# A change to a kernel

A Trainium2 kernel in raw Bass. Each change is traced through the code before it is run; then its result is given, and at the end why.

## The inputs

From the reference program:

~~~python
kernel_name = 'mk_gnn_resnorm_d4_gnn_r8_d2a9d0'
~~~

The reference program's inputs, by name, type and shape:

~~~text
x: float32 [512, 512]
src: int32 [16384]
dst: int32 [16384]
edge_weight: float32 [16384]
L0_gnn_Wqkv: float32 [1536, 512]
L0_gnn_bqkv: float32 [1536]
L0_gnn_Wo: float32 [512, 512]
L0_gnn_bo: float32 [512]
L0_gnn_W1: float32 [512, 512]
L0_gnn_b1: float32 [512]
L0_gnn_g1: float32 [512]
L0_gnn_beta1: float32 [512]
L0_gnn_g2: float32 [512]
L0_gnn_beta2: float32 [512]
L1_gnn_wc: float32 [512, 512]
L1_gnn_wn: float32 [512, 512]
L1_gnn_bias: float32 [512]
L2_gnn_Wq: float32 [512, 512]
L2_gnn_bq: float32 [512]
L2_gnn_Wk: float32 [512, 512]
L2_gnn_bk: float32 [512]
L2_gnn_Wv: float32 [512, 512]
L2_gnn_bv: float32 [512]
L2_gnn_Wo: float32 [512, 512]
L2_gnn_bo: float32 [512]
L2_gnn_W1: float32 [512, 1024]
L2_gnn_b1: float32 [1024]
L2_gnn_W2: float32 [1024, 512]
L2_gnn_b2: float32 [512]
L2_gnn_g1: float32 [512]
L2_gnn_be1: float32 [512]
L2_gnn_g2: float32 [512]
L2_gnn_be2: float32 [512]
L3_gnn_W: float32 [512, 1024]
L3_gnn_b: float32 [512]
~~~

## The kernel

This version passes the check below. Parts that the changes do not touch are left out, as marked.

~~~python
import concourse.bass as bass
from concourse import mybir
from contextlib import ExitStack
FP32 = mybir.dt.float32
BF16 = mybir.dt.bfloat16
FP16 = mybir.dt.float16
I32 = mybir.dt.int32
ALU = mybir.AluOpType
ACT = mybir.ActivationFunctionType
AX = mybir.AxisListType
P = 128
N = 512
D = 512
NB = N // P
H = 8
HD = D // H
E_ = 16384
NT = E_ // P
NG = NT // 2
WIN = 32
NWIN = N // WIN
GI = 4
NI = NG // GI
NEG = -1000000000.0
# ... lines 25 to 30 stand in the diff
        order.append(((stage,) + tuple(index), engine))
    for b in range(NB):
        add("QT", (b,), "A")
# ... lines 34 to 50 stand in the diff
    for b in range(NB):
        add("WO", (b,), "D")
# ... lines 53 to 67 left out
    for b in range(NB):
        add("KT2", (b,), "A")
    for b in range(NB):
# ... lines 71 to 79 stand in the diff
        add("WO2", (b,), "D")
    for b in range(NB):
# ... lines 82 to 98 left out
EMPTIED = {}
for _k, (_name, _engine) in enumerate(ORDER):
    EMPTIED[_name] = (_engine, 1 + sum(e == _engine for _, e in ORDER[:_k]))
VECTORS_0 = ["bv0", "bo0", "b10", "g10", "be10", "g20", "be20"]
VECTORS_2 = ["bv2", "bo2", "b22", "g12", "be12", "g22", "be22"]
def gnn_program(nc, a, out):
    ctx = ExitStack()
    with ctx:
        def sb(name, shape, dt=FP32):
            return ctx.enter_context(nc.sbuf_tensor(name, shape, dt))
        def sem(name):
            return ctx.enter_context(nc.semaphore(name))
        key_dram = nc.dram_tensor("key_scratch", [NT, P], FP32, kind="Internal").ap()
        X = sb("X", [P, NB, D])
        XT = sb("XT", [P, NB, N])
        HH = sb("HH", [P, NB, D])
        RB = sb("RB", [P, NB, D])
        QB = sb("QB", [P, NB, N])
        KB = sb("KB", [P, NB, N])
        VB = sb("VB", [P, NB, D])
        WA = sb("WA", [P, 3, NB, D])
        WB = sb("WB", [P, NB, D])
        WC = sb("WC", [P, NB, D])
# ... lines 122 to 136 stand in the diff
        ident = sb("ident", [P, P])
        ones_row = sb("ones_row", [1, P])
# ... lines 139 to 143 left out
        nmax = sb("nmax", [P, H * NB])
# ... lines 145 to 153 left out
        row = sb("row", [1, 4 * P])
        hf = HH[:, :, :].rearrange("p b n -> p (b n)")
# ... lines 156 to 175 stand in the diff
        ring = bank[4:8]
        group_bank = [bank[i][:, 0:NB * 2 * WIN].rearrange("p (b k n) -> p b k n", b=NB, k=2) for i in range(2)]
        loads = {}
        def load_sem(name):
            loads[name] = sem("ld_" + name)
            return loads[name]
        ring_full = sem("ring_full")
        act_emptied = sem("act_emptied")
        dve_emptied = sem("dve_emptied")
# ... lines 185 to 193 left out
        zeroed = sem("zeroed")
        diag_set = sem("diag_set")
        compared = sem("compared")
        flags_done = sem("flags_done")
# ... lines 198 to 203 left out
        group_folded = sem("group_folded")
        group_added = sem("group_added")
        bias_built = sem("bias_built")
        count_built = sem("count_built")
# ... lines 208 to 213 stand in the diff
        out_taken = sem("out_taken")
        stats_ready = sem("stats_ready")
# ... lines 216 to 220 left out
        centered = sem("centered")
        soft_exp = sem("soft_exp")
        soft_sum = sem("soft_sum")
# ... lines 224 to 230 stand in the diff
            eng.wait_ge(act_emptied if engine == "A" else dve_emptied, count)
        def wait_full(eng, name):
            eng.wait_ge(ring_full, POS[name] + 1)
        def bank_of(name):
            return ring[POS[name] % R]
        def blocks(w):
            return w.rearrange("(k p) n -> p k n", p=P)
# ... lines 238 to 242 left out
        slot = {v: i for i, v in enumerate(VECTORS_0)} | {v: i for i, v in enumerate(VECTORS_2)} | \
            {"bias1": 7, "b3": 8}
        @block.sync
        def _(sp):
            def load(name, dst, src):
                sp.dma_start(dst, src).then_inc(loads[name], 16)
# ... lines 249 to 256 left out
            sp.wait_ge(key_ready, 1)
            sp.dma_start(key_dram, nat[:, 3, :]).then_inc(key_stored, 16)
            load("wk0", WA[:, 1, :, :], blocks(a["wqkv0"][:, D:2 * D]))
            sp.wait_ge(key_stored, 16)
            flat = key_dram.rearrange("t e -> (t e)")
            for c in range(4):
                load(f"key{c}", G[:, c * 4096:(c + 1) * 4096], flat[c * 4096:(c + 1) * 4096].partition_broadcast(P))
# ... lines 264 to 294 stand in the diff
            sp.wait_ge(out_stored, 16 * NB)
        @block.gpsimd
        def _(pool):
            steps = [0]
            def link(ins):
                steps[0] += 1
                ins.then_inc(pool_step, 1)
                pool.wait_ge(pool_step, steps[0])
# ... lines 303 to 305 left out
            pool.memset(ones_row[:, :], 1.0).then_inc(consts, 1)
# ... lines 307 to 314 left out
            pool.memset(A_SD[:, :, :], 0.0).then_inc(zeroed, 1)
            link(pool.memset(W_SD[:, :, :], NEG))
# ... lines 317 to 331 stand in the diff
                with pool.Fori(0, NI) as i:
                    for q in range(GI):
# ... lines 334 to 341 left out
            pool.engine_nop().then_inc(count_built, 1)
            def resid(out_, x_, vector):
                pool.tensor_tensor(out_, x_, vec[:, slot[vector], :], ALU.add).then_inc(resid_ready, 1)
            pool.wait_ge(bias_built, 1)
            pool.wait_ge(loads["x"], 16)
            pool.wait_ge(loads["bo0"], 16)
            pool.wait_ge(loads["be20"], 16)
# ... lines 349 to 356 stand in the diff
                pool.wait_ge(h_ready, b + 1)
                resid(RB[:, b, :], HH[:, b, :], "b10")
            pool.wait_ge(loads["bias1"], 16)
            for b in range(NB):
                pool.wait_ge(x_ready, b + 1)
                resid(RB[:, b, :], X[:, b, :], "bias1")
            pool.wait_ge(loads["bo2"], 16)
# ... lines 364 to 378 stand in the diff
                resid(VB[:, b, :], X[:, b, :], "be22")
            pool.wait_ge(loads["b22"], 16)
# ... lines 381 to 387 left out
        def _(act):
            act.wait_ge(loads["col"], 16)
            act.activation(q0s[:, 0, :], col[:, 0, :], ACT.Copy, scale=SCALE).then_inc(act_step, 1)
            act.activation(q0s[:, 1, :], col[:, 2, :], ACT.Copy, scale=SCALE).then_inc(act_step, 1)
            act.wait_ge(act_step, 2)
            def evac(name, dst, bias=None, scale=1.0, func=ACT.Identity, src=None):
                wait_full(act, name)
                src = bank_of(name)[:, :] if src is None else src(bank_of(name))
                if bias is None:
                    ins = act.activation(dst, src, ACT.Copy, scale=scale)
                else:
                    ins = act.activation(dst, src, func, bias=bias, scale=scale)
                ins.then_inc(act_emptied, 1)
            def turned(name, dst, b):
                evac(name, dst[:, :, b * P:(b + 1) * P], src=lambda t: t[:, :].rearrange("p (k n) -> p k n", k=NB))
            n_std = [0]
            def std():
                act.wait_ge(stats_ready, n_std[0] + 1)
                k = n_std[0] % 2
                act.activation(sd[:, k, :], mv[:, k, 1:2], ACT.Sqrt, bias=eps[:, :]).then_inc(std_ready, 1)
                n_std[0] += 1
            for b in range(NB):
# ... lines 410 to 415 stand in the diff
                act.activation(cnt_g[:, q % 2, :, :], group_bank[q % 2][:, :, 0, :], ACT.Copy).then_inc(count_ready, 1)
            act.wait_ge(base_ready, 1)
# ... lines 418 to 422 left out
            with act.Else():
                with act.Fori(0, NWIN) as w:
                    with act.Fori(0, NI) as i:
                        for q in range(GI):
                            take_counts(w * NG + i * GI + q, q)
            for b in range(NB):
# ... lines 429 to 436 stand in the diff
            for h in range(H):
                for b in range(NB):
                    if h + 1 < H:
                        exp0(h + 1, b)
# ... lines 441 to 447 stand in the diff
                std()
                turned(("HT", b), XT, b)
# ... lines 450 to 458 left out
            for b in range(NB):
                turned(("X2T", b), XT, b)
            for b in range(NB):
# ... lines 462 to 479 stand in the diff
            for b in range(NB):
                turned(("OT2", b), XT, b)
# ... lines 482 to 495 left out
        def _(dve):
            steps = [0]
            def link(ins):
                steps[0] += 1
                ins.then_inc(dve_step, 1)
                dve.wait_ge(dve_step, steps[0])
# ... lines 502 to 506 left out
            dve.scalar_tensor_tensor(out=nat[:, 3, :], in0=nat[:, 1, :], scalar=float(N), in1=nat[:, 0, :],
                                     op0=ALU.mult, op1=ALU.add).then_inc(key_ready, 1)
            dve.tensor_reduce(mm[:, 0:1], nat[:, 1, :], AX.X, ALU.min).then_inc(tile_ranges, 1)
            dve.tensor_reduce(mm[:, 1:2], nat[:, 1, :], AX.X, ALU.max).then_inc(tile_ranges, 1)
# ... lines 511 to 518 left out
            link(dve.tensor_reduce(base_row[:, NG:NG + 1], row[:, 3 * P:3 * P + NG], AX.X, ALU.max))
            dve.tensor_scalar(wide_i[:, :], base_row[:, NG:NG + 1], float(WIN - 1), None,
# ... lines 521 to 572 stand in the diff
                for j in range(2):
                    ins = dve.tensor_scalar(oh[:, pair, j, :], iota_n[:, :], srcT[:, bass.ds(t + j, 1)], None,
# ... lines 575 to 613 stand in the diff
            link_sem = sem("dve_link")
            count = [0]
            def link(ins):
                count[0] += 1
                ins.then_inc(link_sem, 1)
                dve.wait_ge(link_sem, count[0])
            for b in range(NB):
# ... lines 621 to 645 stand in the diff
                    dve.wait_ge(count_built, 1)
                    dve.tensor_reduce(cnt_s[:, :], A_SD[:, :, :], AX.X, ALU.add).then_inc(degree_ready, 1)
                    wait_emptied(dve, ("AD", NB - 1))
                    dve.tensor_reduce(cnt_d[:, :], A_DS[:, :, :], AX.X, ALU.add).then_inc(degree_ready, 1)
# ... lines 650 to 653 left out
            dve.wait_ge(exp_done, H * NB)
            link(dve.reciprocal(rsum[:, :], psum_of[:, :]))
            by_row = rsum[:, :].rearrange("p (h b) -> p b h", b=NB)
            for b in range(NB):
                dve.wait_ge(out_full, b + 1)
# ... lines 659 to 706 left out
            dve.wait_ge(loads["bv2"], 16)
            for b in range(NB):
# ... lines 709 to 741 stand in the diff
                dve.wait_ge(resid_ready, 4 * NB + b + 1)
                take(("WO2", b), HH[:, b, :], RB[:, b, :])
                norm_affine(HH[:, b, :], HH[:, b, :], "g12", vec[:, slot["be12"], :], None).then_inc(h_ready, 1)
# ... lines 745 to 756 left out
        def _(pe):
            def claim(name):
                k = POS[name]
                if k >= R:
                    wait_emptied(pe, ORDER[k - R][0])
                return bank_of(name)
            def product(name, lhs, rhs_, n_k=NB):
                t = claim(name)
                for k in range(n_k):
                    last = nc.tensor.matmul(t[:, :], lhs(k), rhs_(k), start=(k == 0), stop=(k == n_k - 1))
                last.then_inc(ring_full, 1)
            def turn(name, block_of):
                t = claim(name)
                for k in range(NB):
                    last = nc.tensor.transpose(t[:, k * P:(k + 1) * P], block_of(k), ident[:, :])
                last.then_inc(ring_full, 1)
            def cols(t, k, b):
                return t[:, k, b * P:(b + 1) * P]
            pe.wait_ge(consts, 6)
            pe.wait_ge(tile_ranges, 2)
            for k in range(2):
                last = nc.tensor.matmul(bank[3][0:1, k * P:(k + 1) * P], mm[:, k:k + 1], ident[:, :], start=True,
                                        stop=True)
            last.then_inc(ranges_turned, 1)
            pe.wait_ge(loads["ew"], 16)
            for k in range(4):
                last = nc.tensor.transpose(bank[2][:, k * P:(k + 1) * P], nat[:, k, :], ident[:, :])
            last.then_inc(edges_turned, 1)
# ... lines 785 to 787 left out
            pe.wait_ge(loads["xT"], 16)
            pe.wait_ge(loads["wq0"], 16)
            for b in range(NB):
                product(("QT", b), lambda k: cols(WA[:, 0, :, :], k, b), lambda k: XT[:, k, :])
            pe.wait_ge(loads["wk0"], 16)
# ... lines 793 to 800 stand in the diff
                pe.wait_ge(group_folded, g + 1)
                pe.wait_ge(group_added, g + 1)
# ... lines 803 to 809 stand in the diff
                        last = nc.tensor.matmul(gb[:, b, 1, :], src1, rhs[:, s, t, 3, :], start=False,
                                                stop=(j == 1))
                last.then_inc(group_full, 1)
# ... lines 813 to 819 left out
            with pe.Else():
                with pe.Fori(0, NWIN) as w:
                    with pe.Fori(0, NI // 2) as ii:
# ... lines 823 to 856 stand in the diff
                if h < H - 1:
                    last.then_inc(head_done, 1)
            pe.wait_ge(out_full, NB)
            pe.nop().then_inc(head_done, 1)
            for b in range(NB):
                pe.wait_ge(out_taken, b + 1)
                turn(("OT", b), lambda k: cols(HH, b, k))
            pe.wait_ge(loads["wo0"], 16)
# ... lines 865 to 867 left out
            pe.wait_ge(loads["w10"], 16)
# ... lines 869 to 875 left out
            pe.wait_ge(loads["wcn"], 32)
# ... lines 877 to 887 left out
            for b in range(NB):
                pe.wait_ge(x_ready, NB + b + 1)
                turn(("X2T", b), lambda k: cols(X, b, k))
# ... lines 891 to 932 stand in the diff
            pe.wait_ge(loads["wo2"], 16)
# ... lines 934 to 940 left out
            pe.wait_ge(loads["w12a"], 16)
            pe.wait_ge(loads["w12b"], 16)
            for f in range(2 * NB):
                w1 = WC if f < NB else W_SD
                product(("FT", f), lambda k: cols(w1, k, f % NB), lambda k: XT[:, k, :])
# ... lines 946 to 952 stand in the diff
                    pe.wait_ge(x_ready, 2 * NB + b + 1)
# ... lines 954 to 966 stand in the diff
           L2_gnn_W2, L2_gnn_b2, L2_gnn_g1, L2_gnn_be1, L2_gnn_g2, L2_gnn_be2, L3_gnn_W, L3_gnn_b):
# ... lines 968 to 970 left out
    def turned(w):
        return np.ascontiguousarray(np.asarray(w).T)
# ... lines 973 to 993 left out
~~~

## The check

Each version is built for the chip and then run in the instruction-level simulator with its race detector on. The run must end, and the outputs must be finite and agree with the reference within bounds. A version can fail by a data race, a semaphore race, a deadlock, NaN or inf, wrong values, a read of memory that it has not written, or a refusal by the build. The simulator fills memory that was never written with NaN and refuses most reads of bytes that still belong to an earlier tile.

## Change 1, to the kernel above

~~~diff
--- before.py
+++ after.py
@@ -25,6 +25,9 @@
 EPS = 1e-05
 SCALE = HD ** -0.5
 R = 4
+NU = 2 * NB
+UN = N // 2
+UNIT_HEADS = [0, 2, 4, 6, 1, 3, 5, 7]
 def ring_order():
     order = []
     def add(stage, index, engine):
@@ -34,17 +37,16 @@
     for b in range(NB):
         add("KT", (b,), "A")
     for b in range(NB):
-        add("V", (b,), "D")
-    for b in range(NB):
-        add("BD", (b,), "D")
-    for b in range(NB):
-        add("AD", (b,), "A")
-    for b in range(NB):
-        add("S", (0, b), "D")
+        add("V", (b,), "A")
     for h in range(H):
         for b in range(NB):
-            if h + 1 < H:
-                add("S", (h + 1, b), "D")
+            add("S", (h, b), "A")
+    for b in range(NB):
+        add("BD", (b,), "D")
+    for b in range(NB):
+        add("AD", (b,), "A")
+    for h in range(H):
+        for b in range(NB):
             add("PT", (h, b), "AD"[b % 2])
     for b in range(NB):
         add("OT", (b,), "A")
@@ -71,9 +73,9 @@
         add("QT2", (b,), "A")
     for b in range(NB):
         add("V2", (b,), "D")
-    for m in range(NB):
-        for h in range(H):
-            add("ST", (m, h), "A")
+    for u in range(NU):
+        for p in range(H // 2):
+            add("ST", (u, p), "A")
     for b in range(NB):
         add("OT2", (b,), "A")
     for b in range(NB):
@@ -122,15 +124,18 @@
         A_SD = sb("A_SD", [P, NB, N])
         W_SD = sb("W_SD", [P, NB, N])
         G = sb("G", [P, E_])
-        probs = G[:, 0:8 * N].rearrange("p (b n) -> p b n", b=8)
-        probsT = G[:, 4096:8192].rearrange("p (s m n) -> p s m n", s=2, m=NB)
+        probs = G[:, :].rearrange("p (k n) -> p k n", n=N)
+        wqkv2 = G[:, 0:6144].rearrange("p (w k n) -> p w k n", w=3, k=NB)
         wcn = G[:, 8192:12288].rearrange("p (w k n) -> p w k n", w=2, k=NB)
-        A_DS = G[:, 12288:14336].rearrange("p (k n) -> p k n", k=NB)
-        B_DS = G[:, 14336:16384].rearrange("p (k n) -> p k n", k=NB)
-        sT = G[:, 0:8192].rearrange("p (s h n) -> p s h n", s=2, h=H)
-        max_tree = G[:, 8192:10240].rearrange("p (h n) -> p h n", h=4)
-        sum_tree = G[:, 10240:12288].rearrange("p (h n) -> p h n", h=4)
+        w22 = G[:, 12288:16384].rearrange("p (k n) -> p k n", k=2 * NB)
+        sT = G[:, 0:8192].rearrange("p (s h n) -> p s h n", s=4, h=H)
+        max_tree = G[:, 8192:9216].rearrange("p (h n) -> p h n", h=4)
+        sum_tree = G[:, 9216:11264].rearrange("p (s h n) -> p s h n", s=2, h=4)
+        share = G[:, 11264:11520]
         FT = G[:, 0:4096].rearrange("p (f n) -> p f n", f=2 * NB)
+        A_DS = WA[:, 0, :, :]
+        B_DS = WA[:, 1, :, :]
+        probsT = [XT, WA[:, 2, :, :]]
         vec = sb("vec", [P, 9, D])
         col = sb("col", [P, 6, NB])
         q0s = sb("q0s", [P, 2, NB])
@@ -156,20 +161,20 @@
         src_i = hf[:, 0:128].bitcast(I32)
         dst_i = hf[:, 128:256].bitcast(I32)
         nat = hf[:, 256:768].rearrange("p (k e) -> p k e", k=4)
-        tr = sb("tr", [P, 4, NT + 2])
+        tr = sb("tr", [P, 4, NT + 4])
         srcT, dstT, ewT, keyT = (tr[:, k, :] for k in range(4))
         later_mask = hf[:, 768:1024]
-        junk = hf[:, 1024:1280].bitcast(BF16).rearrange("p (s e) -> p s e", s=2)
-        later = hf[:, 1280:1408]
-        dstrel = hf[:, 1408:1536]
-        w_rest = hf[:, 1536:1664]
-        parts = hf[:, 1664:1856].bitcast(BF16).rearrange("p (t k) -> p t k", k=3)
-        iota_w = hf[:, 1856:1872].bitcast(FP16)
-        mm = hf[:, 1872:1874]
-        base_bc = hf[:, 1874:1874 + NG]
+        later = hf[:, 1024:1152]
+        w_rest = hf[:, 1152:1280]
+        dstrel = hf[:, 1280:1280 + NT + 2 * GI]
+        parts = hf[:, 1416:1416 + 3 * (NT + 2 * GI) // 2].bitcast(BF16).rearrange("p (t k) -> p t k", k=3)
+        iota_w = hf[:, 1620:1636].bitcast(FP16)
+        mm = hf[:, 1636:1638]
+        base_bc = hf[:, 1638:1638 + NG]
         rf = RB[:, :, :].rearrange("p b n -> p (b n)")
-        oh = rf[:, 0:1024].bitcast(BF16).rearrange("p (g t n) -> p g t n", g=2, t=2)
+        junk = rf[:, 0:1024].bitcast(BF16).rearrange("p (s e) -> p s e", s=2 * GI)
         rhs = rf[:, 1024:2048].bitcast(BF16).rearrange("p (s t k n) -> p s t k n", s=2, t=2 * GI, k=4)
+        oh = X[:, :, :].rearrange("p b n -> p (b n)").bitcast(BF16).rearrange("p (g t n) -> p g t n", g=4, t=2)
         iota_n = sb("iota_n", [P, N], FP16)
         cnt_g = sb("cnt_g", [P, 2, NB, WIN])
         bank = [ctx.enter_context(nc.psum_tensor(f"bank{i}", [P, 512], FP32)) for i in range(8)]
@@ -208,6 +213,7 @@
         dve_step = sem("dve_step")
         act_step = sem("act_step")
         pool_step = sem("pool_step")
+        row_max = sem("row_max")
         exp_done = sem("exp_done")
         out_full = sem("out_full")
         head_done = sem("head_done")
@@ -224,7 +230,7 @@
         soft_ready = sem("soft_ready")
         notadj_ready = sem("notadj_ready")
         out_stored = sem("out_stored")
-        NADJ = sb("NADJ", [P, N])
+        NADJ = sb("NADJ", [P, 2, UN])
         block = ctx.enter_context(nc.Block())
         def wait_emptied(eng, name):
             engine, count = EMPTIED[name]
@@ -264,31 +270,29 @@
                 if c == 0:
                     load("wv0", WA[:, 2, :, :], blocks(a["wqkv0"][:, 2 * D:3 * D]))
                     load("bv0", vec[:, slot["bv0"], :], a["bqkv0"][2 * D:3 * D].partition_broadcast(P))
-            load("x", X[:, :, :], blocks(a["x"]))
             load("wo0", WB[:, :, :], blocks(a["wo0"]))
             load("w10", WC[:, :, :], blocks(a["w10"]))
             for v in VECTORS_0[1:] + ["bias1", "b3"]:
                 load_vector(v)
-            sp.wait_ge(flags_done, 1)
-            sp.dma_start(wcn[:, 0, :, :], blocks(a["wc"])).then_inc(loads["wcn"], 16)
-            sp.dma_start(wcn[:, 1, :, :], blocks(a["wn"])).then_inc(loads["wcn"], 16)
-            wait_full(sp, ("V", NB - 1))
-            for k, w in enumerate(("wq2", "wk2", "wv2")):
-                sp.dma_start(WA[:, k, :, :], blocks(a[w])).then_inc(loads["wqkv2"], 16)
+            sp.wait_ge(bias_built, 1)
+            load("x", X[:, :, :], blocks(a["x"]))
             wait_full(sp, ("BD", NB - 1))
             load("w12b", W_SD[:, :, :], blocks(a["w12"][:, D:2 * D]))
+            wait_full(sp, ("PT", H - 1, NB - 1))
+            sp.dma_start(wcn[:, 1, :, :], blocks(a["wn"])).then_inc(loads["wcn"], 16)
+            sp.dma_start(wcn[:, 0, :, :], blocks(a["wc"])).then_inc(loads["wcn"], 16)
+            for k, w in enumerate(("wq2", "wk2", "wv2")):
+                sp.dma_start(wqkv2[:, k, :, :], blocks(a[w])).then_inc(loads["wqkv2"], 16)
             wait_full(sp, ("WO", NB - 1))
             load("wo2", WB[:, :, :], blocks(a["wo2"]))
+            load("w3a", WA[:, 1, :, :], blocks(a["w3"][0:D, :]))
+            load("w3b", WA[:, 2, :, :], blocks(a["w3"][D:2 * D, :]))
+            load("w22", w22, a["w22"].rearrange("(k p) n -> p k n", p=P))
             wait_full(sp, ("W1", NB - 1))
             load("w12a", WC[:, :, :], blocks(a["w12"][:, 0:D]))
             sp.wait_ge(x_ready, NB)
             for v in VECTORS_2:
                 load_vector(v)
-            wait_full(sp, ("V2", NB - 1))
-            load("w22", WA[:, 0:2, :, :], a["w22"].rearrange("(g k p) n -> p g k n", p=P, k=NB))
-            load("w3a", WA[:, 2, :, :], blocks(a["w3"][0:D, :]))
-            wait_full(sp, ("WO2", NB - 1))
-            load("w3b", WB[:, :, :], blocks(a["w3"][D:2 * D, :]))
             for b in range(NB):
                 sp.wait_ge(h_ready, 2 * NB + b + 1)
                 sp.dma_start(out[b * P:(b + 1) * P, :], HH[:, b, :]).then_inc(out_stored, 16)
@@ -317,15 +321,17 @@
             for b in range(NB):
                 pool.affine_select(out=W_SD[:, b, :], in_=W_SD[:, b, :], compare_op=ALU.not_equal, fill=0.0,
                                    base=b * P, pattern=[[-1, N]], channel_multiplier=1).then_inc(diag_set, 1)
+            for ap_ in (dstrel[:, NT:NT + 2 * GI], parts[:, NT:NT + 2 * GI, :]):
+                pool.memset(ap_, 0.0).then_inc(zeroed, 1)
             pool.iota(window_i[:, :], pattern=[[WIN, NWIN]], base=0, channel_multiplier=0).then_inc(zeroed, 1)
-            pool.memset(tr[:, :, NT:NT + 2], 0.0).then_inc(zeroed, 1)
+            pool.memset(tr[:, :, NT:NT + 4], 0.0).then_inc(zeroed, 1)
             def add_counts(g, q, base):
                 pool.wait_ge(count_ready, g + 1)
                 pool.wait_ge(group_added, g + 2)
                 win = A_SD[:, :, bass.ds(base, WIN)]
                 pool.tensor_tensor(win, win, cnt_g[:, q % 2, :, :], ALU.add).then_inc(group_added, 1)
             pool.wait_ge(base_ready, 1)
-            pool.wait_ge(zeroed, 3)
+            pool.wait_ge(zeroed, 5)
             pool.engine_nop().then_inc(group_added, 2)
             wide = pool.value_load(wide_i[0:1, 0:1], min_val=0, max_val=1)
             with pool.If(wide < 1):
@@ -349,8 +355,6 @@
             for b in range(NB):
                 resid(RB[:, b, :], X[:, b, :], "bo0")
             for b in range(NB):
-                if b == 0:
-                    pool.wait_ge(head_done, H)
                 resid(QB[:, b, :], X[:, b, :], "be20")
             pool.wait_ge(loads["b10"], 16)
             for b in range(NB):
@@ -364,15 +368,14 @@
             for b in range(NB):
                 pool.wait_ge(x_ready, NB + b + 1)
                 resid(RB[:, b, :], X[:, b, :], "bo2")
-            for m in range(NB):
-                pool.wait_ge(soft_exp, m + 1)
-                if m:
-                    pool.wait_ge(soft_ready, m)
-                s = sT[:, m % 2, :, :]
-                link(pool.tensor_tensor(sum_tree[:, :, :], s[:, 0:4, :], s[:, 4:8, :], ALU.add))
-                link(pool.tensor_tensor(sum_tree[:, 0:2, :], sum_tree[:, 0:2, :], sum_tree[:, 2:4, :], ALU.add))
-                pool.tensor_tensor(sum_tree[:, 0, :], sum_tree[:, 0, :], sum_tree[:, 1, :],
-                                   ALU.add).then_inc(soft_sum, 1)
+            for u in range(NU):
+                pool.wait_ge(soft_exp, u + 1)
+                if u >= 2:
+                    pool.wait_ge(soft_ready, u - 1)
+                e, t = sT[:, u % 4, :, :], sum_tree[:, u % 2, :, :]
+                link(pool.tensor_tensor(t, e[:, 0:4, :], e[:, 4:8, :], ALU.add))
+                link(pool.tensor_tensor(t[:, 0:2, :], t[:, 0:2, :], t[:, 2:4, :], ALU.add))
+                pool.tensor_tensor(t[:, 0, :], t[:, 0, :], t[:, 1, :], ALU.add).then_inc(soft_sum, 1)
             pool.wait_ge(loads["be22"], 16)
             pool.wait_ge(out_full, 2 * NB)
             for b in range(NB):
@@ -410,6 +413,14 @@
                 evac(("QT", b), QB[:, b, :], bias=q0s[:, 0, b:b + 1], scale=SCALE)
             for b in range(NB):
                 evac(("KT", b), KB[:, b, :], bias=col[:, 1, b:b + 1])
+            for b in range(NB):
+                evac(("V", b), VB[:, b, :])
+            for h in range(H):
+                for b in range(NB):
+                    k = h * NB + b
+                    if k % 8 == 0:
+                        act.wait_ge(compared, 2 * GI + (k // 8 + 1) * (NT // 4))
+                    evac(("S", h, b), probs[:, k, :])
             def take_counts(g, q):
                 act.wait_ge(group_full, g + 1)
                 act.wait_ge(group_added, g + 1)
@@ -429,8 +440,8 @@
                 evac(("AD", b), A_DS[:, b, :])
             def exp0(h, b):
                 k = h * NB + b
-                act.wait_ge(dve_emptied, EMPTIED[("S", h, b)][1])
-                act.activation(probs[:, k % 8, :], probs[:, k % 8, :], ACT.Exp, bias=nmax[:, k:k + 1], scale=-1.0,
+                act.wait_ge(row_max, k + 1)
+                act.activation(probs[:, k, :], probs[:, k, :], ACT.Exp, bias=nmax[:, k:k + 1], scale=-1.0,
                                accum_out=psum_of[:, k:k + 1]).then_inc(exp_done, 1)
             for b in range(NB):
                 exp0(0, b)
@@ -441,7 +452,7 @@
                     if b % 2 == 0:
                         if b == 0 and h >= 2:
                             act.wait_ge(head_done, h - 1)
-                        turned(("PT", h, b), probsT[:, h % 2, :, :], b)
+                        turned(("PT", h, b), probsT[h % 2], b)
             for b in range(NB):
                 turned(("OT", b), XT, b)
             for b in range(NB):
@@ -462,18 +473,17 @@
                 evac(("KT2", b), KB[:, b, :], bias=col[:, 3, b:b + 1])
             for b in range(NB):
                 evac(("QT2", b), QB[:, b, :], bias=q0s[:, 1, b:b + 1], scale=SCALE)
-            def exp2(m):
-                s = sT[:, m % 2, :, :]
-                act.wait_ge(centered, m + 1)
-                act.activation(s, s, ACT.Exp).then_inc(soft_exp, 1)
-            for m in range(NB):
-                for h in range(H):
-                    if m >= 2 and h == 0:
-                        act.wait_ge(head_done, H + m - 1)
-                    evac(("ST", m, h), sT[:, m % 2, h, :])
-                if m:
-                    exp2(m - 1)
-            exp2(NB - 1)
+            def exp2(u):
+                act.wait_ge(centered, u + 1)
+                act.activation(sT[:, u % 4, :, :], sT[:, u % 4, :, :], ACT.Exp).then_inc(soft_exp, 1)
+            for u in range(NU):
+                if u >= 4:
+                    act.wait_ge(head_done, H + u - 3)
+                for p in range(H // 2):
+                    evac(("ST", u, p), sT[:, u % 4, 2 * p:2 * p + 2, :].rearrange("p h n -> p (h n)"))
+                if u:
+                    exp2(u - 1)
+            exp2(NU - 1)
             for b in range(NB):
                 act.wait_ge(out_full, NB + b + 1)
                 act.activation(HH[:, b, :], bank[b][:, :], ACT.Copy).then_inc(out_taken, 1)
@@ -521,52 +531,45 @@
                               ALU.is_gt).then_inc(base_ready, 1)
             dve.wait_ge(edges_turned, 1)
             link(dve.tensor_copy(tr[:, :, 0:NT], bank[2][:, :].rearrange("p (k t) -> p k t", k=4)))
-            link(dve.tensor_copy(parts[:, :, 0], ewT[:, 0:NT]))
-            link(dve.tensor_tensor(w_rest, ewT[:, 0:NT], parts[:, :, 0], ALU.subtract))
-            link(dve.tensor_copy(parts[:, :, 1], w_rest))
-            link(dve.tensor_tensor(w_rest, w_rest, parts[:, :, 1], ALU.subtract))
-            link(dve.tensor_copy(parts[:, :, 2], w_rest))
+            link(dve.tensor_copy(parts[:, 0:NT, 0], ewT[:, 0:NT]))
+            link(dve.tensor_tensor(w_rest, ewT[:, 0:NT], parts[:, 0:NT, 0], ALU.subtract))
+            link(dve.tensor_copy(parts[:, 0:NT, 1], w_rest))
+            link(dve.tensor_tensor(w_rest, w_rest, parts[:, 0:NT, 1], ALU.subtract))
+            link(dve.tensor_copy(parts[:, 0:NT, 2], w_rest))
             dve.wait_ge(base_spread, 1)
             link(dve.tensor_copy(base_bc, bank[3][:, 2 * P:2 * P + NG]))
             dve.wait_ge(consts, 6)
-            dve.engine_nop().then_inc(compared, 2)
+            dve.engine_nop().then_inc(compared, 2 * GI)
             for c in range(4):
                 dve.wait_ge(loads[f"key{c}"], 16)
                 with dve.Fori(0, NI // 4) as i:
-                    for q in range(GI):
-                        t = i * (2 * GI) + (c * (NT // 4) + 2 * q)
-                        for j, width in ((0, 2 * P), (1, P)):
-                            dve.wait_ge(compared, t + (j + 1))
-                            dve.scalar_tensor_tensor(
-                                out=junk[:, j, 0:width], in0=G[:, bass.ds(t * P + j * P, width)],
-                                scalar=keyT[:, bass.ds(t + j, 1)], in1=later_mask[:, 0:width],
-                                op0=ALU.is_equal, op1=ALU.mult, accum_out=later[:, bass.ds(t + j, 1)]).then_inc(compared, 1)
-            dve.wait_ge(compared, NT + 2)
+                    t0 = i * (2 * GI) + c * (NT // 4)
+                    dve.wait_ge(compared, t0 + 2 * GI)
+                    for j in range(2 * GI):
+                        width = P * (2 - j % 2)
+                        dve.scalar_tensor_tensor(
+                            out=junk[:, j, 0:width], in0=G[:, bass.ds((t0 + j) * P, width)],
+                            scalar=keyT[:, bass.ds(t0 + j, 1)], in1=later_mask[:, 0:width],
+                            op0=ALU.is_equal, op1=ALU.mult,
+                            accum_out=later[:, bass.ds(t0 + j, 1)]).then_inc(compared, 1)
+            dve.wait_ge(compared, NT + 2 * GI)
             link(dve.tensor_scalar(later, later, 0.0, None, ALU.is_equal))
-            dve.tensor_tensor(parts, parts, later.rearrange("p (t k) -> p t k", k=1).broadcast_to([P, NT, 3]),
+            now = parts[:, 0:NT, :]
+            dve.tensor_tensor(now, now, later.rearrange("p (t k) -> p t k", k=1).broadcast_to([P, NT, 3]),
                               ALU.mult).then_inc(flags_done, 1)
             dve.wait_ge(flags_done, 1)
-            dve.wait_ge(loads["bv0"], 16)
-            for b in range(NB):
-                wait_full(dve, ("V", b))
-                dve.tensor_tensor(VB[:, b, :], bank_of(("V", b))[:, :], vec[:, slot["bv0"], :],
-                                  ALU.add).then_inc(dve_emptied, 1)
             dve.wait_ge(diag_set, NB)
-            dve.wait_ge(zeroed, 3)
+            dve.wait_ge(zeroed, 5)
             dve.engine_nop().then_inc(group_folded, 2)
-            def build_rhs(turn, slot_, i):
-                t0 = i * 2 * GI
-                if turn is not None:
-                    dve.wait_ge(group_folded, turn * GI + 2)
-                eq = rhs[:, slot_, :, 0, :]
-                rel = dstrel[:, bass.ds(t0, 2 * GI)].rearrange("p (t k) -> p t k", k=1)
-                dve.tensor_tensor(eq, iota_w.rearrange("p (k n) -> p k n", k=1).broadcast_to([P, 2 * GI, WIN]),
-                                  rel.broadcast_to([P, 2 * GI, WIN]), ALU.is_equal).then_inc(rhs_part, 1)
-                return eq
-            def scale_rhs(slot_, i):
+            def build_rhs(slot_, i, count):
                 t0 = i * 2 * GI
                 eq = rhs[:, slot_, :, 0:1, :]
+                rel = dstrel[:, bass.ds(t0, 2 * GI)].rearrange("p (t k) -> p t k", k=1)
                 w = parts[:, bass.ds(t0, 2 * GI), :].rearrange("p t (k n) -> p t k n", n=1)
+                dve.tensor_tensor(rhs[:, slot_, :, 0, :],
+                                  iota_w.rearrange("p (k n) -> p k n", k=1).broadcast_to([P, 2 * GI, WIN]),
+                                  rel.broadcast_to([P, 2 * GI, WIN]), ALU.is_equal).then_inc(rhs_part, 1)
+                dve.wait_ge(rhs_part, count)
                 dve.tensor_tensor(rhs[:, slot_, :, 1:4, :], eq.broadcast_to([P, 2 * GI, 3, WIN]),
                                   w.broadcast_to([P, 2 * GI, 3, WIN]), ALU.mult).then_inc(rhs_ready, 1)
             def onehots(t, pair):
@@ -575,39 +578,39 @@
                                             ALU.is_equal)
                 ins.then_inc(onehot_ready, 1)
             def sweep(g0, r0, base_of):
+                build_rhs(0, 0, r0 + 1)
                 onehots(0, 0)
+                onehots(2, 1)
                 with dve.Fori(0, NI // 2) as ii:
                     for s in range(2):
                         i = ii * 2 + s
-                        turn = r0 + i
-                        build_rhs(turn, s, i)
-                        dve.wait_ge(rhs_part, turn + 1)
-                        scale_rhs(s, i)
                         for q in range(GI):
                             g = i * GI + q
+                            if q == 1:
+                                build_rhs(1 - s, i + 1, r0 + (i + 2))
                             base = base_of(g)
                             win = W_SD[:, :, bass.ds(base, WIN)]
+                            onehots(g * 2 + 4, (q + 2) % 4)
                             dve.wait_ge(count_ready, g0 + g + 1)
                             dve.scalar_tensor_tensor(out=win, in0=cnt_g[:, q % 2, :, :], scalar=0.0, in1=win,
                                                      op0=ALU.is_equal, op1=ALU.mult).then_inc(bias_cleared, 1)
-                            onehots(g * 2 + 2, (q + 1) % 2)
                             dve.wait_ge(bias_cleared, g0 + g + 1)
                             dve.tensor_tensor(win, win, group_bank[q % 2][:, :, 1, :],
                                               ALU.add).then_inc(group_folded, 1)
                             dve.wait_ge(group_folded, g0 + g + 3)
             wide = dve.value_load(wide_i[0:1, 0:1], min_val=0, max_val=1)
             with dve.If(wide < 1):
-                dve.tensor_tensor(dstrel.rearrange("p (g j) -> p g j", j=2),
+                dve.tensor_tensor(dstrel[:, 0:NT].rearrange("p (g j) -> p g j", j=2),
                                   dstT[:, 0:NT].rearrange("p (g j) -> p g j", j=2),
                                   base_bc.rearrange("p (g j) -> p g j", j=1).broadcast_to([P, NG, 2]),
                                   ALU.subtract).then_inc(dve_step, 1)
                 dve.wait_ge(dve_step, steps[0] + 1)
                 sweep(0, 0, lambda g: dve.value_load(base_i[0:1, bass.ds(g, 1)], min_val=0, max_val=N - WIN))
             with dve.Else():
-                dve.tensor_copy(dstrel, dstT[:, 0:NT]).then_inc(dve_step, 1)
+                dve.tensor_copy(dstrel[:, 0:NT], dstT[:, 0:NT]).then_inc(dve_step, 1)
                 dve.wait_ge(dve_step, steps[0] + 1)
                 with dve.Fori(0, NWIN) as w:
-                    sweep(w * NG, w * NI, lambda g: w * WIN)
+                    sweep(w * NG, w * (NI + 1), lambda g: w * WIN)
                     dve.tensor_scalar(dstrel, dstrel, float(WIN), None, ALU.subtract).then_inc(dve_step, 1)
                     dve.wait_ge(dve_step, w + (steps[0] + 2))
             dve.engine_nop().then_inc(bias_built, 1)
@@ -621,25 +624,23 @@
                 wait_full(dve, ("BD", b))
                 dve.tensor_copy(B_DS[:, b, :], bank_of(("BD", b))[:, :]).then_inc(dve_emptied, 1)
             dve.wait_ge(dve_emptied, EMPTIED[("BD", NB - 1)][1])
-            def scores(h, b):
+            def row_least(h, b):
                 k = h * NB + b
-                if k >= 8:
-                    wait_full(dve, ("PT", (k - 8) // NB, (k - 8) % NB))
-                wait_full(dve, ("S", h, b))
-                dve.tensor_tensor_reduce(out=probs[:, k % 8, :], in0=bank_of(("S", h, b))[:, :], in1=B_DS[:, b, :],
+                dve.tensor_tensor_reduce(out=probs[:, k, :], in0=probs[:, k, :], in1=B_DS[:, b, :],
                                          scale=-1.0, scalar=3.0e38, op0=ALU.add, op1=ALU.min,
-                                         accum_out=nmax[:, k:k + 1]).then_inc(dve_emptied, 1)
-            for b in range(NB):
-                scores(0, b)
+                                         accum_out=nmax[:, k:k + 1]).then_inc(row_max, 1)
+            wait_emptied(dve, ("S", H - 1, NB - 1))
+            for b in range(NB):
+                row_least(0, b)
             for h in range(H):
                 for b in range(NB):
                     if h + 1 < H:
-                        scores(h + 1, b)
+                        row_least(h + 1, b)
                     if b % 2:
                         if b == 1 and h >= 2:
                             dve.wait_ge(head_done, h - 1)
                         wait_full(dve, ("PT", h, b))
-                        dve.tensor_copy(probsT[:, h % 2, :, b * P:(b + 1) * P],
+                        dve.tensor_copy(probsT[h % 2][:, :, b * P:(b + 1) * P],
                                         bank_of(("PT", h, b))[:, :].rearrange("p (k n) -> p k n", k=NB)
                                         ).then_inc(dve_emptied, 1)
                 if h == 1:
@@ -709,33 +710,35 @@
                 wait_full(dve, ("V2", b))
                 dve.tensor_tensor(VB[:, b, :], bank_of(("V2", b))[:, :], vec[:, slot["bv2"], :],
                                   ALU.add).then_inc(dve_emptied, 1)
-            def center(m):
-                s = sT[:, m % 2, :, :]
-                if m:
-                    dve.wait_ge(centered, m)
-                wait_emptied(dve, ("ST", m, H - 1))
-                link(dve.tensor_tensor(max_tree[:, :, :], s[:, 0:4, :], s[:, 4:8, :], ALU.max))
+            def center(u):
+                x = sT[:, u % 4, :, :]
+                if u:
+                    dve.wait_ge(centered, u)
+                wait_emptied(dve, ("ST", u, H // 2 - 1))
+                link(dve.tensor_tensor(max_tree[:, :, :], x[:, 0:4, :], x[:, 4:8, :], ALU.max))
                 link(dve.tensor_tensor(max_tree[:, 0:2, :], max_tree[:, 0:2, :], max_tree[:, 2:4, :], ALU.max))
                 link(dve.tensor_tensor(max_tree[:, 0, :], max_tree[:, 0, :], max_tree[:, 1, :], ALU.max))
-                dve.tensor_tensor(s, s, max_tree[:, 0:1, :].broadcast_to([P, H, N]),
+                dve.tensor_tensor(x, x, max_tree[:, 0:1, :].broadcast_to([P, H, UN]),
                                   ALU.subtract).then_inc(centered, 1)
-            def weigh(m):
-                s = sT[:, m % 2, :, :]
-                dve.wait_ge(soft_sum, m + 1)
-                link(dve.reciprocal(max_tree[:, 1, :], sum_tree[:, 0, :]))
-                link(dve.scalar_tensor_tensor(out=max_tree[:, 1, :], in0=A_DS[:, m, :], scalar=0.0,
-                                              in1=max_tree[:, 1, :], op0=ALU.is_gt, op1=ALU.mult))
-                if m:
-                    dve.wait_ge(head_done, H + m)
-                dve.tensor_scalar(NADJ[:, :], A_DS[:, m, :], 0.0, 1.0 / H, ALU.is_equal,
+            def weigh(u):
+                e = sT[:, u % 4, :, :]
+                edges = A_DS[:, u // 2, u % 2 * UN:(u % 2 + 1) * UN]
+                if u >= 2:
+                    dve.wait_ge(head_done, H + u - 1)
+                dve.tensor_scalar(NADJ[:, u % 2, :], edges, 0.0, 1.0 / H, ALU.is_equal,
                                   ALU.mult).then_inc(notadj_ready, 1)
-                dve.tensor_tensor(s, s, max_tree[:, 1:2, :].broadcast_to([P, H, N]), ALU.mult).then_inc(soft_ready, 1)
-                dve.wait_ge(soft_ready, m + 1)
-            for m in range(NB):
-                center(m)
-                if m:
-                    weigh(m - 1)
-            weigh(NB - 1)
+                dve.wait_ge(soft_sum, u + 1)
+                link(dve.reciprocal(share, sum_tree[:, u % 2, 0, :]))
+                link(dve.scalar_tensor_tensor(out=share, in0=edges, scalar=0.0, in1=share, op0=ALU.is_gt,
+                                              op1=ALU.mult))
+                dve.tensor_tensor(e, e, share.rearrange("p (h n) -> p h n", h=1).broadcast_to([P, H, UN]),
+                                  ALU.mult).then_inc(soft_ready, 1)
+                dve.wait_ge(soft_ready, u + 1)
+            for u in range(NU + 2):
+                if u < NU:
+                    center(u)
+                if u >= 2:
+                    weigh(u - 2)
             for v in ("g12", "be12", "g22"):
                 dve.wait_ge(loads[v], 16)
             for b in range(NB):
@@ -793,8 +796,19 @@
             for b in range(NB):
                 product(("KT", b), lambda k: cols(WA[:, 1, :, :], k, b), lambda k: XT[:, k, :])
             pe.wait_ge(loads["wv0"], 16)
-            for b in range(NB):
-                product(("V", b), lambda k: cols(XT, k, b), lambda k: WA[:, 2, k, :])
+            pe.wait_ge(loads["bv0"], 16)
+            for b in range(NB):
+                t = claim(("V", b))
+                nc.tensor.matmul(t[:, :], ones_row[:, :], vec[0:1, slot["bv0"], :], start=True, stop=False)
+                for k in range(NB):
+                    last = nc.tensor.matmul(t[:, :], cols(XT, k, b), WA[:, 2, k, :], start=False, stop=(k == NB - 1))
+                last.then_inc(ring_full, 1)
+            wait_emptied(pe, ("KT", NB - 1))
+            for h in range(H):
+                r = slice((h % 2) * HD, (h % 2 + 1) * HD)
+                for b in range(NB):
+                    nc.tensor.matmul(claim(("S", h, b))[:, :], QB[r, h // 2, b * P:(b + 1) * P], KB[r, h // 2, :],
+                                     start=True, stop=True).then_inc(ring_full, 1)
             def group(g, oh_count, turn_count, q, s):
                 pe.wait_ge(onehot_ready, oh_count)
                 pe.wait_ge(rhs_ready, turn_count)
@@ -803,7 +817,7 @@
                 gb = group_bank[q % 2]
                 for b in range(NB):
                     for j in range(2):
-                        src1 = oh[:, q % 2, j, b * P:(b + 1) * P]
+                        src1 = oh[:, q, j, b * P:(b + 1) * P]
                         t = 2 * q + j
                         nc.tensor.matmul(gb[:, b, :, :], src1, rhs[:, s, t, 0:2, :], start=(j == 0), stop=False)
                         nc.tensor.matmul(gb[:, b, 1, :], src1, rhs[:, s, t, 2, :], start=False, stop=False)
@@ -823,34 +837,24 @@
                         for s in range(2):
                             i = ii * 2 + s
                             for q in range(GI):
-                                group(w * NG + i * GI + q, w * (NG + 1) + i * GI + (q + 1), w * NI + i + 1, q, s)
+                                group(w * NG + i * GI + q, w * (NG + 2) + i * GI + (q + 1), w * (NI + 1) + i + 1, q, s)
             pe.wait_ge(bias_built, 1)
             for b in range(NB):
                 turn(("BD", b), lambda k: cols(W_SD, k, b))
             pe.wait_ge(count_built, 1)
             for b in range(NB):
                 turn(("AD", b), lambda k: cols(A_SD, k, b))
-            wait_emptied(pe, ("KT", NB - 1))
-            def score(h, b):
-                r = slice((h % 2) * HD, (h % 2 + 1) * HD)
-                t = claim(("S", h, b))
-                nc.tensor.matmul(t[:, :], QB[r, h // 2, b * P:(b + 1) * P], KB[r, h // 2, :], start=True,
-                                 stop=True).then_inc(ring_full, 1)
-            for b in range(NB):
-                score(0, b)
             wait_emptied(pe, ("V", NB - 1))
             for h in range(H):
                 for b in range(NB):
-                    if h + 1 < H:
-                        score(h + 1, b)
                     pe.wait_ge(exp_done, h * NB + b + 1)
-                    turn(("PT", h, b), lambda k: cols(probs, (h * NB + b) % 8, k))
+                    turn(("PT", h, b), lambda k: cols(probs, h * NB + b, k))
                 wait_emptied(pe, ("PT", h, NB - 2))
                 wait_emptied(pe, ("PT", h, NB - 1))
                 for b in range(NB):
                     for m in range(NB):
                         last = nc.tensor.matmul(bank[b][:, h * HD:(h + 1) * HD],
-                                                probsT[:, h % 2, m, b * P:(b + 1) * P],
+                                                probsT[h % 2][:, m, b * P:(b + 1) * P],
                                                 VB[:, m, h * HD:(h + 1) * HD], start=(m == 0), stop=(m == NB - 1))
                     if h == H - 1:
                         last.then_inc(out_full, 1)
@@ -891,42 +895,49 @@
             wait_emptied(pe, ("X2T", NB - 1))
             pe.wait_ge(loads["wqkv2"], 48)
             for b in range(NB):
-                product(("KT2", b), lambda k: cols(WA[:, 1, :, :], k, b), lambda k: XT[:, k, :])
-            for b in range(NB):
-                product(("QT2", b), lambda k: cols(WA[:, 0, :, :], k, b), lambda k: XT[:, k, :])
-            for b in range(NB):
-                product(("V2", b), lambda k: cols(XT, k, b), lambda k: WA[:, 2, k, :])
-            def heads_out(m):
-                pe.wait_ge(notadj_ready, m + 1)
-                pe.wait_ge(soft_ready, m + 1)
-                for b in range(NB):
+                product(("KT2", b), lambda k: cols(wqkv2[:, 1, :, :], k, b), lambda k: XT[:, k, :])
+            for b in range(NB):
+                product(("QT2", b), lambda k: cols(wqkv2[:, 0, :, :], k, b), lambda k: XT[:, k, :])
+            for b in range(NB):
+                product(("V2", b), lambda k: cols(XT, k, b), lambda k: wqkv2[:, 2, k, :])
+            def heads_out(u):
+                m = u // 2
+                pe.wait_ge(notadj_ready, u + 1)
+                pe.wait_ge(soft_ready, u + 1)
+                for j in range(2):
+                    b = u % 2 * 2 + j
+                    n = slice(j * P, (j + 1) * P)
                     def others(start, stop):
-                        return nc.tensor.matmul(bank[b][:, :], NADJ[:, b * P:(b + 1) * P], VB[:, m, :], start=start,
+                        return nc.tensor.matmul(bank[b][:, :], NADJ[:, u % 2, n], VB[:, m, :], start=start,
                                                 stop=stop, skip_group_check=True)
                     if m < NB - 1:
                         others(m == 0, False)
-                    for h in range(H):
-                        last = nc.tensor.matmul(bank[b][:, h * HD:(h + 1) * HD], sT[:, m % 2, h, b * P:(b + 1) * P],
+                    for i, h in enumerate(UNIT_HEADS):
+                        last = nc.tensor.matmul(bank[b][:, h * HD:(h + 1) * HD], sT[:, u % 4, i, n],
                                                 VB[:, m, h * HD:(h + 1) * HD], start=False, stop=False,
                                                 skip_group_check=True)
                     if m == NB - 1:
                         others(False, True).then_inc(out_full, 1)
                 if m < NB - 1:
                     last.then_inc(head_done, 1)
-            for m in range(NB):
-                for h in range(H):
-                    if m == 0 and h % 2 == 0:
-                        wait_emptied(pe, ("KT2", NB - 1))
-                        wait_emptied(pe, ("QT2", NB - 1))
-                    r = slice((h % 2) * HD, (h % 2 + 1) * HD)
-                    t = claim(("ST", m, h))
-                    nc.tensor.matmul(t[:, :], KB[r, h // 2, m * P:(m + 1) * P], QB[r, h // 2, :], start=True,
-                                     stop=True).then_inc(ring_full, 1)
-                if m == 1:
+                else:
+                    pe.nop().then_inc(head_done, 1)
+            wait_emptied(pe, ("KT2", NB - 1))
+            wait_emptied(pe, ("QT2", NB - 1))
+            for u in range(NU + 3):
+                if u < NU:
+                    m, n = u // 2, slice(u % 2 * UN, (u % 2 + 1) * UN)
+                    for p in range(H // 2):
+                        t = claim(("ST", u, p))
+                        for i, h in enumerate(UNIT_HEADS[2 * p:2 * p + 2]):
+                            r = slice((h % 2) * HD, (h % 2 + 1) * HD)
+                            last = nc.tensor.matmul(t[:, i * UN:(i + 1) * UN], KB[r, h // 2, m * P:(m + 1) * P],
+                                                    QB[r, h // 2, n], start=True, stop=True)
+                        last.then_inc(ring_full, 1)
+                if u == 3:
                     wait_emptied(pe, ("V2", NB - 1))
-                if m:
-                    heads_out(m - 1)
-            heads_out(NB - 1)
+                if u >= 3:
+                    heads_out(u - 3)
             for b in range(NB):
                 pe.wait_ge(out_taken, NB + b + 1)
                 turn(("OT2", b), lambda k: cols(HH, b, k))
@@ -946,7 +957,7 @@
             wait_emptied(pe, ("FT", 2 * NB - 1))
             pe.wait_ge(loads["w22"], 16)
             for b in range(NB):
-                product(("FF", b), lambda k: cols(FT, k, b), lambda k: WA[:, k // NB, k % NB, :], n_k=2 * NB)
+                product(("FF", b), lambda k: cols(FT, k, b), lambda k: w22[:, k, :], n_k=2 * NB)
             pe.wait_ge(loads["w3a"], 16)
             for b in range(NB + 1):
                 if b < NB:
@@ -954,13 +965,13 @@
                     turn(("X3T", b), lambda k: cols(X, b, k))
                 if b:
                     wait_emptied(pe, ("X3T", b - 1))
-                    product(("Z1", b - 1), lambda k: cols(XT, k, b - 1), lambda k: WA[:, 2, k, :])
+                    product(("Z1", b - 1), lambda k: cols(XT, k, b - 1), lambda k: WA[:, 1, k, :])
             for b in range(NB):
                 product(("NST", b), lambda k: cols(X, k, b), lambda k: A_SD[:, k, :])
             wait_emptied(pe, ("NST", NB - 1))
             pe.wait_ge(loads["w3b"], 16)
             for b in range(NB):
-                product(("Z2", b), lambda k: cols(QB, k, b), lambda k: WB[:, k, :])
+                product(("Z2", b), lambda k: cols(QB, k, b), lambda k: WA[:, 2, k, :])
 def kernel(x, src, dst, edge_weight, L0_gnn_Wqkv, L0_gnn_bqkv, L0_gnn_Wo, L0_gnn_bo, L0_gnn_W1, L0_gnn_b1,
            L0_gnn_g1, L0_gnn_beta1, L0_gnn_g2, L0_gnn_beta2, L1_gnn_wc, L1_gnn_wn, L1_gnn_bias, L2_gnn_Wq,
            L2_gnn_bq, L2_gnn_Wk, L2_gnn_bk, L2_gnn_Wv, L2_gnn_bv, L2_gnn_Wo, L2_gnn_bo, L2_gnn_W1, L2_gnn_b1,
~~~

### Trace

1. The hunks, in diff order.
- Constants NU=8, UN=256, UNIT_HEADS. Ring order becomes QT, KT, V, 32 S, BD, AD, PT, with V and S emptied by ACT. ST becomes (u, p).
- G aliases are redrawn (probs, wqkv2, w22, sT, trees, share). A_DS, B_DS and probsT move to WA and XT. `tr` grows, the scratch in HH is repacked, junk goes to RB and oh to X.
- Semaphore row_max is added and NADJ is split.
- SP loads are reordered.
- Pool: tail memsets, zeroed 5, `head_done` wait removed, sum loop over u.
- ACT: V and S evacuation, exp0, exp2.
- DVE: compare batches, earlier rhs and one-hots, row_least, center/weigh.
- PE: V bias row, S moved early, oh index, layer-2 units, new weight operands.

2. Scratch sizes. dstrel is 1280:1416, parts is 1416:1620 (204 words = 136*3 bf16), iota_w 1620:1636, mm 1636:1638, base_bc 1638:1702, so nothing overlaps. junk is 8*256 bf16 = 1024 words, beside rhs at 1024:2048. oh is 4*2*512 bf16 = 2048 words, exactly X. SBUF growth is 32 bytes.

3. Pool tails. `zeroed` counts A_SD 1, dstrel tail 2, parts tail 3, iota 4, tr 5; the printed waits ask 5. Waits in omitted lines cannot be judged. The last one-hot, g=63, reads t = 130 and 131, inside 132. The last build_rhs reads t0 = 128..135, inside 136 and zeroed.

4. Compare loop. The nop gives 8. At c=0, i=0 the wait is 8; at i=1 it is 16; at c=3, i=3, t0=120, it is 128. Each is met by all earlier trips, and the eight junk slots are distinct within a trip. ACT waits `2 * GI + (k // 8 + 1) * (NT // 4)`: k=0 needs 40, so tiles 0..31 are done with G[0:4096], where probs 0..7 go. k=24 needs 136, all tiles. No cycle: the comparisons need key loads, constants and PE steps that stand ahead of QT.

5. Sweep. onehot_ready is 2 before group 0, and group g needs g+1 on pair q; `onehots(g * 2 + 4, (q + 2) % 4)` fills group g+2 and overwrites the pair of g-2, already folded. build_rhs at q=1 fills slot 1-s for i+1. That slot's last reader, q=3 of turn i-1, is folded. rhs_part expects r0+1, r0+2, ..., r0+17, 17 per window, which matches `w * (NI + 1)`. PE wide counts use NG+2 and NI+1, consistent.

6. Can x land on oh too soon? SP now waits `bias_built`, which follows every fold, and a fold follows the PE group. The trailing one-hots precede those folds on the strictly FIFO VectorE queue. Closed.

7. V and S. `ones_row` and bv0 have waits, and the first matmul starts the group with the rest accumulating. S is evacuated to probs[:, k], then `row_least` waits for the last S and raises row_max, and exp0 waits k+1. Pool's QB overwrite lost its head_done wait; S matmuls precede the group matmuls on PE, and bias_built follows the latter, so QB is no longer read.

8. Aliases. A_DS over wq0, B_DS over wk0 and probsT over XT/wv0 are written only after later PE work signals full, and the Trainium skill says matmuls complete in program order. SP loads into G after PT(7,3) is full, when all probs have been transposed. w3a and w3b land on B_DS and probsT[1] after WO. A_DS in WA[:,0] is not reloaded. wqkv2 (0:6144) meets sT only after ST is full, which is behind V2.

9. Layer-2 indices. Unit u has m=u//2 and half u%2; heads are in the order 0,2,4,6,1,3,5,7 both when written by the ST matmuls and when read by `enumerate(UNIT_HEADS)`. The banks are u%2*2+j, started at m=0 for u=0 (0,1) and u=1 (2,3). Two start=True matmuls in one ST bank write disjoint columns, so data survives. sum_tree slot u%2 waits soft_ready u-1, which is weigh(u-2). ACT's reuse of sT at u=4 waits H+1, heads_out(0); at u=7, H+4.

10. Can the units deadlock? heads_out(0) is at PE u=3, needing weigh(0), which is at DVE u=2, needing center(2) and soft_sum 1. ACT has evacuated units 0..3 without waiting on head_done. At ACT u=4, H+1 follows. At u=7, heads_out(3) needs weigh(3), at DVE u=5, and ACT has emptied unit 5. No cycle.

11. head_done in layer 2. Units 0..5 use `last.then_inc(head_done, 1)`, units 6 and 7 use `pe.nop().then_inc(head_done, 1)`. From H=8 the intended values are 9..14 for units 0..5, then 15 and 16. weigh(7) does `dve.wait_ge(head_done, H + u - 1)` = 14, meaning unit 5 is finished, before rewriting NADJ[:, 1, :], which unit 5 reads.

12. Can another increment meet 14? The Trainium skill's PSUM page says a nop is a sequencer instruction and its increment can fire while earlier matmuls are in flight. The nop of unit 6 needs only notadj_ready 7 and soft_ready 7, both from weigh(6). weigh(6) waits head_done 13, unit 4 complete, not unit 5. Unit 6 adds 18 matmuls (two blocks of eight heads plus one), which the 64-deep queue can hold, so dispatch need not wait for unit 5's last matmul. With the value at 13, the nop can make it 14 first.

13. Is there a wait before that nop that drains PE? None of out_full is awaited there, unlike layer 0, where `pe.wait_ge(out_full, NB)` stands right before its nop. So weigh(7)'s wait can be met by two different increments, and its NADJ write then is not ordered behind unit 5's reads. The timing would normally be benign, since weigh(7) has its own work, but the ordering is missing. Other head_done waits top out at 12 (ACT) and 13 (weigh(6)); 13 precedes soft_ready 7 and is safe.

14. Weighing. The repacking, counts and pipeline close. The remaining exposure is the unguarded nop sharing head_done with matmul increments, met by the wait for 14. A detector that treats a nop as sequencer-only should report the semaphore before the consequent NADJ data race. If the nop is modelled in order with matmuls, the version would pass. The forecast is a semaphore race.

Verdict before the run: it fails with a semaphore race (chance of passing: 40 in 100).

### Result

The version failed with a semaphore race.

~~~text
SemaphoreRace: PE (I-4778) increments semaphore 132:head_done from 14 to 15 and is not ordered after DVE (I-2968)'s wait for it >= 14, which can be met by PE (I-4757) (incremented it to 14) and also by this update: on hardware the wait may pass after either.
~~~

## Trying a fix

Steps 12 and 13 already found this fault. I-4757 is unit 5's last matmul, raising head_done to 14; I-4778 is unit 6's added `pe.nop()`, raising it to 15; I-2968 is weigh(7)'s wait for H + 6 = 14. The repair must remove that unordered increment.

~~~diff
--- before.py
+++ after.py
@@ -921,6 +921,4 @@
                 if m < NB - 1:
                     last.then_inc(head_done, 1)
-                else:
-                    pe.nop().then_inc(head_done, 1)
             wait_emptied(pe, ("KT2", NB - 1))
             wait_emptied(pe, ("QT2", NB - 1))
~~~

Head_done now ends at 14, raised only by completing matmuls of units 0 to 5 in layer 2. Changed lines ask at most 14; unchanged left-out waits can ask at most 11, the total with which the earlier version ran. No deadlock follows, and units 6 and 7 still signal out_full. The risk is a later fault in the FFN or output part that the stop hid, which looks small. Chance of passing: 86 in 100.

The patched version passed the check.

The pass confirms in the simulator that no awaited count went missing; the patched version was not run on a chip. The patch cures the fault and gives up no overlap: no printed wait asks for 15 or 16. "The repair must remove that unordered increment" is too strong: unit 6's nop could stay behind `pe.wait_ge(out_full, NB + 2)`. Unit 7's nop needs no added wait: it follows the wait for soft_ready 8, which weigh(7) raises after its wait for 14. No run tested this form.

## Why change 1 failed

The rule is on the Trainium skill's PSUM page: a nop's increment can fire while earlier matmuls are in flight. Before the change, the final `heads_out(NB - 1)` raised nothing on head_done, and weigh(3) waited for 11, the last matmul increment. The layer-0 nop stands behind `pe.wait_ge(out_full, NB)`.

A chip can be harmed: weigh(7) may rewrite `NADJ[:, 1, :]` while unit 5 reads it. Not run.

The trace in hindsight. The forecast was right, by the true cause. Steps 11 to 13 decided it, and they hold. The recount agrees: 9..14 for units 0 to 5, then 15 and 16 for the nops, and 2 × (8 + 1) = 18 matmuls in unit 6.

The result settles step 14's doubt about how the checker treats a nop. Step 13's "The timing would normally be benign" was a guess that no run shows. Step 3 left waits in omitted lines open; the pass of the patched version supports its counts in the simulator, as it does the aliases of steps 7 and 8.

To carry over. When a pipeline change adds a nop increment to a semaphore that matmuls also raise, check every wait for a value that a matmul should supply. Unless the nop is ordered after that wait, or behind a wait for those matmuls' completion or an explicit drain, it can supply the value early.
